# A change to a kernel

A Trainium2 kernel in raw Bass for eight cores. Each change is traced through the code before it is run; then its result is given, and at the end why.

## The inputs

From the reference program:

~~~python
kernel_name = 'mk_audio_tower_d1_tok_aud1d768_r4_ddd79c'
~~~

The reference program's inputs, by name, type and shape, before any split over the cores:

~~~text
x: float32 [8, 120000]
L0_tok_conv_w0: float32 [128, 1, 10]
L0_tok_ln_g0: float32 [128]
L0_tok_ln_b0: float32 [128]
L0_tok_conv_w1: float32 [128, 128, 3]
L0_tok_ln_g1: float32 [128]
L0_tok_ln_b1: float32 [128]
L0_tok_conv_w2: float32 [128, 128, 3]
L0_tok_ln_g2: float32 [128]
L0_tok_ln_b2: float32 [128]
L0_tok_conv_w3: float32 [128, 128, 3]
L0_tok_ln_g3: float32 [128]
L0_tok_ln_b3: float32 [128]
L0_tok_conv_w4: float32 [128, 128, 3]
L0_tok_ln_g4: float32 [128]
L0_tok_ln_b4: float32 [128]
L0_tok_conv_w5: float32 [128, 128, 2]
L0_tok_ln_g5: float32 [128]
L0_tok_ln_b5: float32 [128]
L0_tok_conv_w6: float32 [128, 128, 2]
L0_tok_ln_g6: float32 [128]
L0_tok_ln_b6: float32 [128]
L0_tok_fln_g: float32 [128]
L0_tok_fln_b: float32 [128]
L0_tok_proj_w: float32 [128, 192]
L0_tok_proj_b: float32 [192]
L0_attn_w_qkv: float32 [576, 192]
L0_attn_w_proj: float32 [192, 192]
L0_attn_b_proj: float32 [192]
L0_ffn_gate_weight: float32 [8, 192]
L0_ffn_gate_bias: float32 [8]
L0_ffn_w1: float32 [8, 128, 192]
L0_ffn_w2: float32 [8, 192, 128]
L0_ffn_w3: float32 [8, 128, 192]
L0_ffn_sw1: float32 [128, 192]
L0_ffn_sw2: float32 [192, 128]
L0_ffn_sw3: float32 [128, 192]
~~~

## The kernel

This version passes the check below. Parts that the changes do not touch are left out, as marked.

~~~python
# ... lines 1 to 3 stand in the diff
import concourse.bass as bass
from concourse import mybir
f32 = mybir.dt.float32
f16 = mybir.dt.float16
bf16 = mybir.dt.bfloat16
i32 = mybir.dt.int32
ACT = mybir.ActivationFunctionType
ALU = mybir.AluOpType
AX = mybir.AxisListType
CH = 128
BATCH, POS_ALL = 8, 374
CORES = 8
POS = -(-POS_ALL // CORES)
POS_PAD = POS + 1
SAMPLES = 320
X_ALL = 120000
TAPS = [10, 3, 3, 3, 3, 2, 2]
STEP0 = 4096
LAYER_COLS = [STEP0 >> l for l in range(6)]
STEPS = BATCH * POS_PAD * 64 // STEP0
BN = 6
EPS_SUM = CH * 1e-5
ROOT_CH = math.sqrt(CH)
QUAD, HALF = 4, 2
COLS = 512
XROWS = HALF * TAPS[0] * QUAD
SROWS = 3 * TAPS[0] * QUAD
X_LEN = STEP0 * (STEPS + 2) + 8
FRONT_SIZES = {"mask": XROWS, "chunk_sum": 8, "w0": CH, "w0_rows": QUAD * CH, "take_high": 1}
FRONT_COLS = sum(FRONT_SIZES.values())
FRONT_ENDS = np.cumsum(list(FRONT_SIZES.values())).tolist()
FRONT = {name: slice(end - size, end) for (name, size), end in zip(FRONT_SIZES.items(), FRONT_ENDS)}
MAGIC = float(0x5F1FFFF9)
NEWTON1 = (-0.703952253, 0.703952253 * 2.38924456)
NEWTON2 = (-0.5 * (1 + 3.2e-7), 1.5 * (1 + 3.2e-7))
G0, G1, G2, G3 = range(4)
FIRST = {G0: 1, G1: 1, G2: 1, G3: 2}
LAST = {G0: STEPS, G1: STEPS, G2: STEPS, G3: STEPS + 3}
UNITS = [("L0", 6), ("L0", 7), (G2, 0), (G2, 1), ("L0", 0), ("L0", 1), (G0, 0), ("L0", 2), (G0, 1), ("L0", 3),
         (G1, 0), ("L0", 4), (G1, 1), ("L0", 5), (G3, 0), (G3, 1)]
BEHIND = [1] * 4 + [0] * 12
UNIT = {kind: u for u, kind in enumerate(UNITS)}
BANK = [0, 1, 2, 0, 1, 2, 0, 1, 2, 0, 1, 2, 0, 1, 2, 1]
STAGE = [u % 4 for u in range(16)]
VECTOR_CASTS = [[], [UNIT[G2, 1]], [], [], [UNIT[G3, 0]]]
VECTOR_HIGH = [u for place in VECTOR_CASTS for u in place]
TILES = {G0: [(1, t) for t in range(8)], G1: [(1, t) for t in range(8, 16)],
# ... lines 51 to 62 stand in the diff
    return 0 if kind == "L0" else FIRST[kind]
def last_step(kind):
    return STEPS - 1 if kind == "L0" else LAST[kind]
def active(kind, s):
    return first_step(kind) <= s <= last_step(kind)
def layer_active(layer, s):
    return layer not in TAIL_STEPS or TAIL_STEPS[layer][0] <= s <= TAIL_STEPS[layer][1]
def tiles_of(g, s):
    return [(n, layer, t) for n, (layer, t) in enumerate(TILES[g]) if active(g, s) and layer_active(layer, s)]
def half_tiles(g, s, b):
    return [n for n, _, _ in tiles_of(g, s) if n // 4 == b]
def unit_active(u, s):
    kind, b = UNITS[u]
    return active(kind, s) if kind == "L0" else bool(half_tiles(kind, s, b))
def half_order(s):
    return (1, 0) if s > STEPS else (0, 1)
def halves(g):
    return [(s, b) for s in range(FIRST[g], LAST[g] + 1) for b in half_order(s) if half_tiles(g, s, b)]
def half_count(g, s, b):
    return halves(g).index((s, b)) + 1 if (s, b) in halves(g) else step_count(g, s)
def step_count(g, s):
    return sum(x <= s for x, _ in halves(g))
def halo_made(layer, n):
    kind = HALO_UNIT[layer][0]
    return all(active(kind, s) and layer_active(layer, s) for s in (n - 1, n))
def halo_count(layer, n):
    return sum(halo_made(layer, x) for x in range(n + 1))
def in_order(u, s):
    return ORDER.index((u, s)) + 1
def units_at(n):
    units = [u for u in range(16) if unit_active(u, n - BEHIND[u])]
    return units if n <= STEPS else sorted(units, key=lambda u: (UNITS[u] == (G3, 0), u))
# ... lines 95 to 105 left out
def conv_tower(nc, d, keep):
    lasting, gain_s, WH, WL, H5, M, bias, ones, wt, loads, splits = keep
    ident, gains = lasting[:, 0:128], lasting[:, 128:144]
    ctx = ExitStack()
    with ctx:
        def sb(name, shape, dt=f32):
            return ctx.enter_context(nc.sbuf_tensor(name, shape, dt))
        def ps(name, shape):
            return ctx.enter_context(nc.psum_tensor(name, shape, f32))
        def sem(name):
            return ctx.enter_context(nc.semaphore(name))
# ... lines 117 to 130 left out
        gram = sb("gram", [XROWS, XROWS])
        W0P = sb("w0_stacked", [SROWS, QUAD, CH], f16)
# ... lines 133 to 137 left out
        raw = [sb(f"raw_{n}", list(hi.shape)) for n, (_, hi, _) in enumerate(splits)]
        S = sb("windows_stacked", [SROWS, HALF, COLS], f16)
        H = [sb(f"act{l}", [128, 2, LAYER_COLS[l] + 2], f16) for l in range(5)]
# ... lines 141 to 146 left out
        PT1 = sb("proj_turned1", [128, 128])
        PT2 = sb("proj_turned2", [D2, 128])
        PB1 = sb("proj_b_turned1", [128, BROWS])
        PB2 = sb("proj_b_turned2", [D2, BROWS])
# ... lines 151 to 158 stand in the diff
        consts_in = sem("consts_in")
        w1_in = sem("layer_1_w_in")
        w_in = sem("w_in")
        lasting_in = sem("lasting_in")
# ... lines 163 to 172 left out
        join_in = sem("join_weights_in")
        proj_c = sem("proj_centred_done")
        proj_t = sem("proj_turned_done")
        proj_k = sem("proj_turns_kept")
# ... lines 177 to 190 stand in the diff
        z_ready = sem("z_ready")
        q_ready = sem("q_ready")
        v_ready = sem("v_ready")
        rx_ready = sem("rx_ready")
        r_ready = sem("r_ready")
        xn_done = sem("xn_done")
# ... lines 197 to 204 stand in the diff
        gelu_done = sem("gelu_done")
        high_done = {of: sem(f"high_done_{name}") for of, name in ((True, "vector"), (False, "scalar"))}
        low_done = sem("low_done")
        halo = [sem(f"halo{l}") for l in range(5)]
# ... lines 209 to 211 left out
        def every_target(u):
            kind, k = UNITS[u]
            if kind == "L0":
                return [(0, 1 + COLS * k, 0, COLS)]
            if kind == G0:
                return [(1, 1 + COLS * k, 0, COLS)]
            if kind == G1:
                return [(1, 1 + 1024 + COLS * k, 0, COLS)]
            if kind == G2:
# ... lines 221 to 228 left out
        def high_half(eng, u, n):
            s = n - BEHIND[u]
            eng.wait_ge(gelu_done, in_order(u, s))
            kind, part = UNITS[u]
            reader, at = {"L0": (G0 if part < 4 else G1, s), G0: (G2, s - 1), G1: (G2, s - 1),
                          G2: (G3, s), G3: (G3, s)}[kind]
            if at >= FIRST[reader]:
                half = {G2: 0, G3: 1}.get(kind)
                eng.wait_ge(y_ready[reader], step_count(reader, at) if half is None else half_count(reader, at, half))
# ... lines 238 to 240 left out
            for layer, col, c, cols in unit_target(u, s):
                dst, src = act_cols(layer, 0, col, cols, s), A[STAGE[u]][:, c:c + cols]
# ... lines 243 to 260 left out
        def keep_halo(eng, layer, n, reader, count):
            if not halo_made(layer, n):
                return
            eng.wait_ge(y_ready[reader], count)
            wait_low(eng, UNIT[HALO_UNIT[layer]], n - 1)
            last = LAYER_COLS[layer]
            (nc.vector if n > STEPS else nc.gpsimd).tensor_tensor(
                H[layer][:, :, 0:1], H[layer][:, :, last:last + 1], zeros[:], ALU.add).then_inc(halo[layer], 1)
# ... lines 269 to 277 left out
        def _(sp):
            sp.dma_start(front[:], d["front"]).then_inc(consts_in, 16)
            def load_windows(g):
                for j in range(HALF):
                    for k5 in range(2):
                        p = j * 40 + k5 * 20
                        start = (g + 1) * STEP0 + j * 2048 + k5
                        src = d["x5"][:, start:start + 2048]
                        sp.dma_start(X[p:p + 20, :], src.rearrange("k (q n) -> k q n", q=QUAD)).then_inc(x_in, 16)
            def stack_windows(j, g):
                for part, row in ((0, 0), (0, 80), (1, 40)):
                    if row == 0:
# ... lines 290 to 292 left out
                    sp.dma_start(S[row:row + 40, j, :], XHL[j * 40:j * 40 + 40, part, :]).then_inc(s_in[j], 16)
# ... lines 294 to 300 left out
            def step(n):
                if n <= STEPS:
                    if n >= 1:
                        sp.wait_ge(e_ready, in_order(UNIT["L0", 7], n - 1))
                    stack_windows(1, n - 1)
                if not active("L0", n):
                    return
                sp.wait_ge(e_ready, in_order(UNIT["L0", 3], n))
# ... lines 309 to 316 stand in the diff
                step(n)
                for dst, src, done in later[n * share:(n + 1) * share]:
                    sp.dma_start(dst, src).then_inc(done, 16)
            sp.wait_ge(x_in, 64 * (STEPS + 2))
            for j in range(HALF):
                sp.wait_ge(s_in[j], stacked(j, STEPS - 1))
            sp.wait_ge(later_in, 16 * (len(loads) - JOIN_LOADS))
        @block.tensor
        def _(pe):
            pe.wait_ge(lasting_in, 16)
            pe.wait_ge(w0_centred, 1)
            nc.tensor.transpose(GB[:, 0:TAPS[0]], w0c[:], ident[0:TAPS[0], 0:TAPS[0]]).then_inc(w0_turned, 1)
            pe.wait_ge(w0_expanded, 1)
            nc.tensor.matmul(GB[0:XROWS, 0:XROWS], w0x[:], w0x[:], start=True, stop=True).then_inc(w0_turned, 1)
            pe.wait_ge(w0_expanded, 2)
            def gram_z(g):
# ... lines 333 to 335 left out
                nc.tensor.matmul(GB[0:XROWS, :], gram[:], X[:], start=True, stop=True).then_inc(z_ready, 1)
# ... lines 337 to 342 left out
            def gram_r(g):
                pe.wait_ge(rx_ready, g + 2)
# ... lines 345 to 353 left out
            def conv(g, s, first=0, count=8, begins=None):
# ... lines 355 to 359 left out
                if begins:
                    before, at = {G0: (G3, s - 1), G1: (G2, s - 1), G3: (G0, s), G2: (G1, s)}[g]
                    if step_count(before, at):
                        pe.wait_ge(scaled[before], step_count(before, at))
# ... lines 364 to 367 left out
                for n, layer, t in mine:
                    at = s if g == G2 else s - 1
                    v = {1: UNIT["L0", t // 2], 2: UNIT[(G0, G1)[t // 4 % 2], t // 2 % 2],
                         3: UNIT[G2, t // 2 % 2], 4: UNIT[G3, 0], 5: UNIT[G3, 1]}[layer]
                    if t % 2 == 0:
                        wait_low(pe, v, at)
                    taps = TAPS[layer]
                    w = 3 * (layer - 1)
                    src = H[layer - 1]
# ... lines 377 to 383 left out
                    if n == half_tiles(g, s, n // 4)[-1]:
                        last.then_inc(y_ready[g], 1)
# ... lines 386 to 389 left out
            def turn(g, b, n):
# ... lines 391 to 394 left out
                pe.wait_ge(scaled[g], half_count(g, s, b))
# ... lines 396 to 471 left out
            def turn_projection():
                pe.wait_ge(proj_c, 2)
                pe.wait_ge(xn_done, STEPS + 1)
# ... lines 475 to 478 left out
            def with_qkv(dst, w1, w2, cols):
                nc.tensor.matmul(dst, w1[:], wt["qkv1"][:, cols], start=True, stop=False)
                nc.tensor.matmul(dst, w2[:], wt["qkv2"][:, cols], start=False, stop=True).then_inc(qkv_made, 1)
# ... lines 482 to 487 left out
            turn(G2, 0, n)
            turn(G2, 1, n)
            pe.wait_ge(proj_k, 4)
            with_qkv(join_q, PT1, PT2, slice(0, D))
            conv(G3, n, 0, 4)
            with_qkv(join_bias_q, PB1, PB2, slice(0, D))
            turn(G3, 1, n)
            with_qkv(join_bias_kv, PB1, PB2, slice(D, 3 * D))
            with_qkv(join_kv, PT1, PT2, slice(D, 3 * D))
            turn(G3, 0, n)
            keep_busy(FILL["layer 3 gelu"])
            n = STEPS + 2
            conv(G3, n, 4, 3, begins=True)
            keep_busy(FILL["layer 4 norm"])
            turn(G3, 1, n)
            keep_busy(FILL["layer 4 gelu"])
            n = STEPS + 3
            conv(G3, n, 4, 3, begins=True)
# ... lines 506 to 522 stand in the diff
            def chained(ins):
                done[0] += 1
                ins.then_inc(setup, 1)
                dve.wait_ge(setup, done[0])
            dve.wait_ge(consts_in, 16)
            chained(nc.vector.reduce_sum(w0sum[:], w0, AX.X))
            chained(nc.vector.tensor_scalar(w0sum[:], w0sum[:], -1.0 / CH, None, ALU.mult))
            nc.vector.tensor_tensor(w0c[:], w0, w0sum[:].to_broadcast([TAPS[0], CH]), ALU.add).then_inc(w0_centred, 1)
            chained(nc.vector.reduce_sum(row_sum[:], w0_rows, AX.X))
            nc.vector.tensor_scalar(row_sum[:], row_sum[:], -1.0 / CH, None, ALU.mult).then_inc(row_mean, 1)
            dve.wait_ge(w0_turned, 1)
            nc.vector.tensor_copy(
                w0x[:].rearrange("p (j k q) -> p j k q", j=HALF, q=QUAD),
                GB[:, 0:TAPS[0]].unsqueeze(1).unsqueeze(3).to_broadcast([128, HALF, TAPS[0], QUAD]),
            ).then_inc(w0_expanded, 1)
            dve.wait_ge(w0_turned, 2)
            nc.vector.tensor_tensor(gram[:], GB[0:XROWS, 0:XROWS], mask, ALU.mult).then_inc(w0_expanded, 1)
# ... lines 540 to 559 stand in the diff
                    dve.wait_ge(e_ready, in_order(UNIT["L0", QUAD - 1], 0))
                for j in range(HALF):
                    if g >= 0 and stacked(j, g - 1):
                        dve.wait_ge(s_in[j], stacked(j, g - 1))
                nc.vector.tensor_tensor(XN[:], GB[0:XROWS, :], X[:], ALU.mult).then_inc(xn_done, 1)
                dve.wait_ge(xn_done, g + 2)
# ... lines 566 to 584 stand in the diff
                    return
                before, at = {G0: (G3, s - 1), G3: (G0, s), G1: (G2, s - 1), G2: (G1, s)}[g]
                v = UNIT[before, b]
# ... lines 588 to 628 stand in the diff
                        high_half(dve, u, n)
            gram_q(-1)
            first = slice(0, TAPS[1])
            rest = slice(TAPS[1], 16)
# ... lines 633 to 639 stand in the diff
            chained(nc.vector.tensor_scalar(Wsum[:, first], Wsum[:, first], -1.0 / CH, None, ALU.mult))
            chained(nc.vector.tensor_tensor(W[:, first, :], W[:, first, :],
                                            Wsum[:, first].unsqueeze(2).to_broadcast([128, TAPS[1], CH]), ALU.add))
            chained(nc.vector.tensor_copy(WH[:, first, :], W[:, first, :]))
# ... lines 644 to 668 stand in the diff
                for w, mean, centred in ((wt["proj"], p_mean, Pc), (wt["proj_b"], pb_mean, pbc)):
                    chained(nc.vector.reduce_sum(mean[:], w[:], AX.X))
                    yield
                    chained(nc.vector.tensor_scalar(mean[:], mean[:], -1.0 / D, None, ALU.mult))
                    yield
                    nc.vector.tensor_tensor(centred[:], w[:], mean[:].to_broadcast(list(w.shape)), ALU.add).then_inc(proj_c, 1)
                    yield
                out_bias, low = slice(3 * D, 5 * D), slice(32, BROWS)
                chained(nc.vector.tensor_copy(bias[:, out_bias], wt["out_bias"][:]))
                yield
                nc.vector.tensor_tensor(bias[low, out_bias], wt["out_bias"][low, :], bias[low, out_bias], ALU.subtract)
# ... lines 680 to 717 stand in the diff
            low = slice(32, BROWS)
# ... lines 719 to 728 stand in the diff
            nc.scalar.activation(probe[:, 1:2], probe[:, 0:1], ACT.Gelu)
            act.wait_ge(row_link, 1)
            nc.scalar.activation(row_high[:], w0_rows, ACT.Copy).then_inc(row_link, 1)
            act.wait_ge(w_centred, 1)
            nc.scalar.activation(WH[:, TAPS[1]:, :], W[:, TAPS[1]:, :], ACT.Copy).then_inc(w_high, 1)
            act.wait_ge(lasting_in, 16)
            nc.scalar.activation(gain_s[:], gains[:, 0:8], ACT.Copy, scale=ROOT_CH).then_inc(gains_ready, 1)
            act.wait_ge(gains_ready, 1)
            act.wait_ge(act_zero, 2)
            def gelu(u, n):
                s = n - BEHIND[u]
                act.wait_ge(e_ready, in_order(u, s))
                prev = previous_user(STAGE, u, n)
                if prev:
                    wait_low(act, prev[0], prev[1])
                for layer, _, c, cols in unit_target(u, s):
# ... lines 745 to 750 stand in the diff
                        gelu(u, n)
# ... lines 752 to 764 stand in the diff
                             (PB1[:, 0:BROWS:32], join_turns[:, 256:257].to_broadcast([128, 2])),
                             (PB2[:, 0:BROWS:32], join_turns[0:D2, 257:258].to_broadcast([D2, 2]))):
# ... lines 767 to 774 stand in the diff
                if n == STEPS + 1:
                    act.wait_ge(qkv_made, 1)
                    nc.scalar.activation(M[:, 0:D], join_q, ACT.Copy)
                    act.wait_ge(qkv_made, 2)
                    nc.scalar.activation(bias[:, 0:D], join_bias_q, ACT.Copy).then_inc(bias_rounded, 1)
                    act.wait_ge(qkv_made, 3)
                    nc.scalar.activation(bias[:, D:3 * D], join_bias_kv, ACT.Copy).then_inc(bias_rounded, 1)
                    act.wait_ge(qkv_made, 4)
                    nc.scalar.activation(M[:, D:3 * D], join_kv, ACT.Copy)
# ... lines 784 to 789 stand in the diff
            for t, value in ((ones, 1.0), (PB1, 0.0), (PB2, 0.0)):
# ... lines 791 to 796 stand in the diff
            pool.wait_ge(row_link, 1)
            pool.wait_ge(row_link, 2)
            third = slice(0, SROWS // 3)
            nc.gpsimd.tensor_tensor(w0_low[:], w0_rows[third], row_high[third], ALU.subtract)\
                .then_inc(row_link, 1)
            pool.wait_ge(row_link, 3)
            nc.gpsimd.tensor_tensor(row_high[:], row_high[:], take_high.unsqueeze(2).to_broadcast([SROWS, QUAD, CH]),
# ... lines 804 to 818 stand in the diff
                        keep_halo(pool, 1, n, G2, step_count(G2, n - 1))
                    if kind == (G3, 0):
                        keep_halo(pool, 2, n, G3, step_count(G3, n))
                        keep_halo(pool, 3, n, G3, step_count(G3, n))
# ... lines 823 to 836 stand in the diff
GPOS = POS_PAD // GROUPS
TOK = BATCH * GPOS
NTOK = GROUPS * TOK
# ... lines 840 to 872 left out
def tokens_part(nc, keep, wt, out, S, link, out_left):
# ... lines 874 to 876 left out
    with ctx:
        def sb(name, shape, dt=f32):
            return ctx.enter_context(nc.sbuf_tensor(name, shape, dt))
# ... lines 880 to 893 left out
        VN = [sb(f"values_normed_halves{k}", [TOK, GROUPS, HEADS, VSLOT], f16) for k in range(2)]
        ident16 = sb("ident_f16", [128, 128], f16)
        Q = sb("queries", [GPOS, GROUPS, HEADS, SLOT])
        raw = sb("values_as_they_come", [TOK, GROUPS, D])
# ... lines 898 to 916 left out
        stats = sb("tstats", [TOK, 2, BN])
# ... lines 918 to 934 left out
        def wait_high(eng, n):
            eng.wait_ge(S["ex"], n + 1)
            eng.wait_ge(S["p_high_a" if n in SCALAR_HIGH else "p_high"], sum((u in SCALAR_HIGH) == (n in SCALAR_HIGH) for u in range(n + 1)))
# ... lines 938 to 951 left out
        def pair(banks, g):
            return B[banks[g // 2]][:, g % 2 * D:g % 2 * D + D]
        @block.tensor
        def _(pe):
# ... lines 956 to 958 left out
            def turn(src, bank, width, sem_):
# ... lines 960 to 988 left out
            for at, banks in ((D, (3, 2)), (0, (0, 1))):
                for g in range(GROUPS):
                    o = pair(banks, g)
                    nc.tensor.matmul(o, z[:, g_cols(g)], M[:, D + at:2 * D + at], start=True, stop=False)
                    nc.tensor.matmul(o, ones[:], bias[:, D + at:2 * D + at], start=False, stop=True).then_inc(S["qkv"], 1)
# ... lines 994 to 1028 left out
            for k in range(2):
                pe.wait_ge(S["mask"], k + 1)
                for made in ("vn", "vn_h") if k == 0 else ("vn_r",):
                    pe.wait_ge(S[made], 1)
# ... lines 1033 to 1060 left out
            def mix(g):
                pe.wait_ge(S["v_split"], 2)
                for done, made in (("p_high", False), ("p_high_a", True)):
                    pe.wait_ge(S[done], sum((u in SCALAR_HIGH) == made for u in range(CHUNK * (g + 1))))
                pe.wait_ge(S["p_low_v"], sum(u not in POOL_LOW for u in range(CHUNK * (g + 1))))
                pe.wait_ge(S["p_low_p"], sum(u in POOL_LOW for u in range(CHUNK * (g + 1))))
# ... lines 1067 to 1089 left out
            def out_proj(g):
                pe.wait_ge(S["ot_s"], 2 * (g + 1))
                nc.tensor.matmul(pair(KEPT, g), XT1[:, g_cols(g)], wt["op1"][:], start=False, stop=False)
                nc.tensor.matmul(pair(KEPT, g), XT2[:, g_cols(g)], wt["op2"][:], start=False, stop=(g != 0)).then_inc(S["op"], 1)
# ... lines 1094 to 1102 left out
            for g in range(GROUPS):
                pe.wait_ge(S["xn"], g + 1)
                for bank, width, cols in zip(NORMED_BANKS[g // 2], (128, D2), (slice(0, 128), slice(128, D))):
                    nc.tensor.transpose(B[bank][0:width, g_cols(g % 2)], xn[:, g, cols], ident).then_inc(S["yt"], 1)
# ... lines 1107 to 1156 left out
        def _(act):
            A = nc.scalar.activation
            act.wait_ge(S["e6"], 1)
            A(h6[:].rearrange("c (g b j) -> c b g j", g=GROUPS, b=BATCH),
              B[2][:, 0:NTOK].rearrange("c (b g j) -> c b g j", g=GROUPS, b=BATCH), ACT.Gelu, scale=gain_s[:, 6:7], bias=gains[:, 14:15]).then_inc(S["h6"], 1)
            for g in range(GROUPS):
                act.wait_ge(S["fl_e"], g + 1)
                A(z[:, g_cols(g)], B[FINAL_BANKS[g]][:, 0:TOK], ACT.Identity, scale=gain_s[:, 7:8], bias=gains[:, 15:16]).then_inc(S["z"], 1)
            act.wait_ge(S["tiny"], 1)
            A(tiny[:, 1:2], tiny[:, 0:1], ACT.Exp)
            for bank, some in ((3, slice(0, 2)), (2, slice(2, 3))):
                act.wait_ge(S["qkv"], some.stop)
                o = B[bank][:, 0:(some.stop - some.start) * D].rearrange("p (g c) -> p g c", c=D)
                A(v2[:, some, :], o, ACT.Square).then_inc(S["square"], 1)
                A(raw[:, some, :], o, ACT.Copy).then_inc(S["v_raw"], 1)
            act.wait_ge(S["r2"], 1)
            act.wait_ge(S["padded"], 3)
            for g in range(GROUPS):
                act.wait_ge(S["qkv"], GROUPS + max(g + 1, 2))
                A(K[:, g, :, 0:HD], pair((0, 1), g).rearrange("p (h d) -> p h d", h=HEADS), ACT.Copy,
                  scale=r2[:, g:g + 1]).then_inc(S["k_s"], 1)
            act.wait_ge(S["qkv"], 3 * GROUPS)
            for g in range(GROUPS):
                A(Q[:, g, :, 0:HD], pair((6, 7), g)[0:GPOS, :].rearrange("p (h d) -> p h d", h=HEADS), ACT.Copy,
                  scale=r2[0:GPOS, g:g + 1]).then_inc(S["q_s"], 1)
            act.wait_ge(S["kt"], 1)
            A(KT[0][:], B[0][:, 0:NTOK], ACT.Copy).then_inc(S["kt_s"], 1)
            act.wait_ge(S["vn_f"], 1)
            A(VN[0][:].rearrange("p g h d -> p (g h) d")[:, :, HD:2 * HD], vn[:], ACT.Copy).then_inc(S["vn_h"], 1)
            for c in range(1, CHUNKS):
                act.wait_ge(S["kt"], c + 1)
                A(KT[c][:], B[c][:, 0:NTOK], ACT.Copy).then_inc(S["kt_s"], 1)
            act.wait_ge(S["qt"], 1)
            for h in range(CHUNK):
                A(QB[:, :, h, :], B[7][:, 0:GROUPS * CHUNKS * GPOS].rearrange("p (n q) -> p n q", q=GPOS), ACT.Copy,
                  scale=wt["slots"][:, h:h + 1]).then_inc(S["qb"], 1)
            for k, p in VT_SCALAR:
                act.wait_ge(S["vt"], 3 * k + p + 1)
                A(VT[k][:, 2 * p:2 * p + 2, :], turned_values(k, p), ACT.Copy).then_inc(S["vt_s"], 1)
            for n in range(len(UNITS_VV)):
# ... lines 1197 to 1201 left out
                if n in SCALAR_HIGH:
                    A(unit_weights(0, n), scores, ACT.Exp, scale=0.25).then_inc(S["p_high_a"], 1)
                A(Pf[n % len(Pf)], scores, ACT.Exp, scale=0.25).then_inc(S["ex"], 1)
                for k, rows in enumerate((128, 64)):
                    if n == QX_AT[k]:
                        act.wait_ge(S["s0in"], k + 1)
                        A(S0[0:rows, k, :], S0[0:rows, k, :], ACT.Exp, scale=0.25).then_inc(S["ex0"], 1)
                if n == QW_AT:
                    for g in range(GROUPS):
                        act.wait_ge(S["p0t"], max(g + 1, 2))
                        A(P[0][:, g, :, 0:GPOS], query_weights_turned(g), ACT.Copy).then_inc(S["p0_high"], 1)
            A(tiny[:, 1:2], tiny[:, 0:1], ACT.Sigmoid)
            for g in range(GROUPS):
                act.wait_ge(S["ot"], 2 * (g + 1))
                A(XT1[:, g_cols(g)], B[MIXED_BANKS[g]][:, 0:TOK], ACT.Copy).then_inc(S["ot_s"], 1)
                A(XT2[:, g_cols(g)], B[MIXED_BANKS[g]][0:D2, TOK:2 * TOK], ACT.Copy).then_inc(S["ot_s"], 1)
            for n, some in enumerate((slice(0, 2), slice(2, 3))):
                cols, wide = slice(some.start * TOK, some.stop * TOK), slice(0, (some.stop - some.start) * TOK)
                act.wait_ge(S["yt"], 2 * some.stop)
                A(YH[:, cols], B[NORMED_BANKS[n][0]][:, wide], ACT.Copy).then_inc(S["yh"], 1)
                A(YS[0:D2, cols], B[NORMED_BANKS[n][1]][0:D2, wide], ACT.Copy).then_inc(S["yh"], 1)
            act.wait_ge(S["xn"], GROUPS)
            for n, some in enumerate((slice(0, 2), slice(2, 3))):
                A(h0[:, some, :], B[KEPT[n]][:, 0:(some.stop - some.start) * D].rearrange("p (g d) -> p g d", d=D), ACT.Copy).then_inc(S["h0"], 1)
# ... lines 1226 to 1233 left out
        def _(dve):
            v = nc.vector
            count = [0]
            def chained(ins):
                count[0] += 1
                ins.then_inc(link, 1)
                dve.wait_ge(link, count[0])
            def rsqrt(source, n, low=None, eps=None, factor=1.0, dst=None, done=None):
                x, y0, xy, a, y1 = (t[:, 0:n] for t in rt)
                y1 = y1 if dst is None else dst
# ... lines 1244 to 1257 left out
            squares = halves[:, :, 2]
# ... lines 1259 to 1266 left out
            v.tensor_tensor(TA[:], B[0][:, 0:NTOK].rearrange("p (g c) -> p g c", g=GROUPS),
                            r[:, 0:GROUPS].unsqueeze(2).to_broadcast([TOK, GROUPS, CH]), ALU.mult).then_inc(S["t6"], 1)
# ... lines 1269 to 1290 left out
            v.tensor_tensor(vn[:], raw[:].rearrange("p g (h d) -> p (g h) d", h=HEADS),
                            r.unsqueeze(2).to_broadcast([TOK, GROUPS * HEADS, HD]), ALU.mult).then_inc(S["vn_f"], 1)
            dve.wait_ge(S["vn_f"], 1)
            first, second = (VN[k][:].rearrange("p g h d -> p (g h) d") for k in range(2))
            high, low = first[:, :, 0:HD], first[:, :, 2 * HD:3 * HD]
            chained(v.tensor_copy(high, vn[:]))
            v.tensor_tensor(low, vn[:], high, ALU.subtract).then_inc(S["vn"], 1)
# ... lines 1298 to 1300 left out
            v.tensor_copy(second[:, :, HD:2 * HD], low).then_inc(S["vn_r"], 1)
# ... lines 1302 to 1312 left out
            def query_weights_low(g):
                dve.wait_ge(S["p0_high"], max(g + 1, 2))
                v.tensor_tensor(P[1][:, g, :, 0:GPOS], query_weights_turned(g), P[0][:, g, :, 0:GPOS], ALU.subtract).then_inc(S["p0_low"], 1)
# ... lines 1316 to 1341 left out
            def normed_low(n, some):
                cols, wide = slice(some.start * TOK, some.stop * TOK), slice(0, (some.stop - some.start) * TOK)
# ... lines 1344 to 1378 left out
            def before(x, k, n, order, pairs):
                shape = [TOK, GROUPS, n, n]
# ... lines 1381 to 1414 left out
        def _(pool):
# ... lines 1416 to 1446 left out
        def _(sp):
# ... lines 1448 to 1451 left out
JOIN_LOADS = 5
WEIGHTS = {
# ... lines 1454 to 1458 left out
def audio_tower(nc, d, out):
    ctx = ExitStack()
    with ctx:
        def sb(name, shape, dt=f32):
            return ctx.enter_context(nc.sbuf_tensor(name, shape, dt))
        S = {n: ctx.enter_context(nc.semaphore("s_" + n)) for n in TOKEN_SIGNALS}
        link = ctx.enter_context(nc.semaphore("token_link"))
# ... lines 1466 to 1468 left out
        WH = sb("conv_w_high", [128, 16, CH], f16)
        WL = sb("conv_w_low", [128, 16, CH], f16)
        M = sb("proj_qkv", [128, 3 * D])
# ... lines 1472 to 1475 left out
        src = {
# ... lines 1477 to 1481 left out
        loads = [(wt[n][:], src[n]) for n in WEIGHTS]
        splits = []
        for n, shape in SPLIT.items():
            for part, rows in (("a", 128), ("b", D2))[:1 if n == "w2" else 2]:
                hi = sb(f"w_{n}{part}_high", [128, *shape], f16)
                lo = sb(f"w_{n}{part}_low", [rows, *shape], f16)
                wt[f"{n}{part}h"], wt[f"{n}{part}l"] = hi, lo
                srcs = [(0, d[n][0:128])] if part == "a" else [(0, d[n][128:D]), (D2, d[n][128:D])]
# ... lines 1490 to 1493 left out
def layout(inputs):
# ... lines 1495 to 1529 left out
    place = np.arange(TOK)[:, None] % GPOS == np.arange(GPOS)[None, :]
    near_v = np.concatenate([place, np.where(place, 0.0, -VV_FAR)], axis=1).astype(np.float32)
    earlier = np.tril(np.ones((EXPERTS, EXPERTS), np.float32), -1).reshape(1, -1)
    made = {
# ... lines 1534 to 1542 left out
    made = {k: np.ascontiguousarray(a) for k, a in made.items()}
# ... lines 1544 to 1558 left out
~~~

## The check

Each version is built for the chip and then run in the instruction-level simulator with its race detector on. The run must end, and the outputs must be finite and agree with the reference within bounds. A version can fail by a data race, a semaphore race, a deadlock, NaN or inf, wrong values, a read of memory that it has not written, or a refusal by the build. The simulator fills memory that was never written with NaN and refuses most reads of bytes that still belong to an earlier tile.

## Change 1, to the kernel above

~~~diff
--- before.py
+++ after.py
@@ -1,3 +1,4 @@
+import itertools
 import math
 from contextlib import ExitStack
 import numpy as np
@@ -51,12 +52,14 @@
          G2: [(2, t) for t in range(8)],
          G3: [(3, t) for t in range(4)] + [(4, 0), (4, 1), (5, 0)]}
 YPAIR = {G0: 0, G1: 1, G3: 0, G2: 1}
-SPLIT_STEPS = {STEPS + 1: [0, 1, 2, 3, 4], STEPS + 2: [5, 6]}
-JOIN_STEP, JOIN_GROUPS, JOIN_AT = 2, (G0, G1), (2,)
+SPLIT_STEPS = {2: [0, 1, 2], 3: [3], 4: [4], 5: [5], 6: [6]}
+SPLIT_EXPERTS = 3
+SPLIT_BEHIND = [("L0", 7), ("L0", 1), (G0, 1), (G1, 0), ("L0", 5)]
+JOIN_STEP = 4
 FILL = {"layer 3 gelu": 8, "layer 4 norm": 6, "layer 4 gelu": 6, "layer 5 norm": 6, "layer 5 gelu": 6,
         "layer 6 norm": 10, "layer 6 gelu": 2, "last norm": 12, "experts norm": 8, "experts input": 4}
-GRAM_OPS, GRAM_FROM = 7, 3
-EARLY_OPS = 2
+ROOT_BEFORE = {("L0", 6): (G2, 1), (G2, 0): (G0, 0), (G0, 0): (G1, 0), ("L0", 3): (G3, 0)}
+GRAM_ROOT_BEFORE = ("L0", 5)
 TAIL_STEPS = {3: (2, STEPS + 1), 4: (3, STEPS + 2), 5: (4, STEPS + 3)}
 HALO_UNIT = [("L0", 7), (G1, 1), (G2, 1), (G3, 0), (G3, 1)]
 def first_step(kind):
@@ -151,8 +154,12 @@
         zeros = sb("zeros", [128, 2, 1], f16)
         A = [sb(f"gelu{k}", [128, COLS]) for k in range(4)]
         T = [sb(f"scaled{k}", [128, 8, CH]) for k in range(2)]
-        stats = sb("stats", [128, 4, BN])
-        rs = {k: [sb(f"rsqrt_{k}_{n}", [128, w]) for n in range(5)] for k, w in (("g", 8), ("x", 32))}
+        stats = [sb(f"stats{g}", [128, 4, BN]) for g in range(4)]
+        padded = [sb(f"padded_squares{g}", [128, 8]) for g in range(4)]
+        roots = [sb(f"one_over_root{g}", [128, 8]) for g in range(4)]
+        power = sb("minus_half", [128, 32])
+        gram_squares = sb("window_squares", [128, 32])
+        gram_roots = sb("window_roots", [128, 32])
         Y = [ps(f"Y{k}", [128, 8, CH]) for k in range(2)]
         E = [ps(f"E{k}", [128, COLS]) for k in range(3)]
         GB = ps("gram_bank", [128, COLS])
@@ -177,14 +184,13 @@
         qkv_made = sem("proj_qkv_made")
         bias_cleared = sem("bias_buffers_cleared")
         bias_rounded = sem("bias_high_done")
-        raw_in = sem("raw_in")
+        raw_in = [sem(f"raw_in{n}") for n in range(len(splits))]
         mean_ready = sem("conv_w_mean_ready")
         row_mean = sem("w0_rows_mean_ready")
         first_weights = sem("layer_1_weights_ready")
         probe_zero = sem("table_probe_zero")
         split_high = sem("split_high_done")
         tail_low = sem("tail_low_done")
-        tail_link = sem("tail_link")
         row_link = sem("w0_rows_link")
         w_centred = sem("conv_w_centred")
         w_high = sem("conv_w_high_done")
@@ -197,8 +203,12 @@
         xhl_done = sem("xhl_done")
         s_in = [sem(f"s_in{j}") for j in range(HALF)]
         xhigh = sem("xhigh_done")
-        gram_link = sem("gram_link")
-        link = {g: sem(f"norm_link{g}") for g in range(4)}
+        gram_summed = sem("gram_summed")
+        gram_rooted = sem("gram_rooted")
+        summed = {g: sem(f"stats_ready{g}") for g in range(4)}
+        rooted = {g: sem(f"root_ready{g}") for g in range(4)}
+        power_set = sem("minus_half_set")
+        eps_added = sem("eps_added")
         y_ready = {g: sem(f"y_ready{g}") for g in range(4)}
         scaled = {g: sem(f"scaled{g}") for g in range(4)}
         e_ready = sem("e_ready")
@@ -309,8 +319,8 @@
                 stack_windows(0, n)
                 sp.wait_ge(xn_done, n + 2)
                 load_windows(n + 1)
-            later = [(dst, src, join_in) for dst, src in loads[:JOIN_LOADS]]
-            later += [(w[row:row + src.shape[0]], src, raw_in) for w, (srcs, _, _) in zip(raw, splits) for row, src in srcs]
+            later = [(w[row:row + src.shape[0]], src, raw_in[n]) for n, (w, (srcs, _, _)) in enumerate(zip(raw, splits)) for row, src in srcs]
+            later += [(dst, src, join_in) for dst, src in loads[:JOIN_LOADS]]
             later += [(dst, src, later_in) for dst, src in loads[JOIN_LOADS:]]
             share = -(-len(later) // STEPS)
             for n in range(STEPS + 1):
@@ -506,17 +516,21 @@
             keep_busy(FILL["layer 5 norm"])
             turn(G3, 1, n)
             keep_busy(FILL["layer 5 gelu"])
-        def rsqrt_ops(tiles, source, n, at=0):
-            x, y0, xy, a, y1 = (t[:, at:at + n] for t in tiles)
-            v = nc.vector
-            yield lambda: v.tensor_scalar(x, source, 0.0, EPS_SUM, ALU.max, ALU.add)
-            yield lambda: v.tensor_scalar(y0.bitcast(i32), x.bitcast(i32), -0.5, MAGIC, ALU.mult, ALU.add)
-            yield lambda: v.tensor_tensor(xy, x, y0, ALU.mult)
-            yield lambda: v.scalar_tensor_tensor(a, xy, NEWTON1[0], y0, ALU.mult, ALU.mult)
-            yield lambda: (v.scalar_tensor_tensor(y0, a, NEWTON1[1], y0, ALU.add, ALU.mult),
-                           v.scalar_tensor_tensor(xy, a, NEWTON1[1], xy, ALU.add, ALU.mult))[-1]
-            yield lambda: v.scalar_tensor_tensor(a, xy, NEWTON2[0], y0, ALU.mult, ALU.mult)
-            yield lambda: v.scalar_tensor_tensor(y1, a, NEWTON2[1], y0, ALU.add, ALU.mult)
+        def every_square(g, wide):
+            squares = stats[g][:].rearrange("p a (t x) -> p (a t) x", x=3)[:, :, 2]
+            return squares[:, wide]
+        def root_places(g, s):
+            places = [n for n, _, _ in tiles_of(g, s)]
+            return slice(places[0] // 4 * 4, places[-1] // 4 * 4 + 4)
+        def root_pieces(g, s):
+            whole = s <= STEPS and (g, s) != (G2, STEPS)
+            if whole:
+                return [(root_places(g, s), [b for b in range(2) if half_tiles(g, s, b)])]
+            return [(slice(4 * b, 4 * b + 4), [b]) for b in half_order(s) if half_tiles(g, s, b)]
+        def every_piece(g):
+            return [(s, wide, bs) for s in range(FIRST[g], LAST[g] + 1) for wide, bs in root_pieces(g, s)]
+        def root_count(g, s, b):
+            return [n + 1 for n, (at, _, bs) in enumerate(every_piece(g)) if at == s and b in bs][0]
         @block.vector
         def _(dve):
             done = [0]
@@ -540,20 +554,14 @@
             def gram_q(g):
                 dve.wait_ge(z_ready, g + 2)
                 nc.vector.tensor_tensor(Q[:], GB[0:XROWS, :], X[:], ALU.mult).then_inc(q_ready, 1)
-            def gram_rsqrt_ops(g):
+            def gram_sum(g):
                 dve.wait_ge(v_ready, g + 2)
-                base = GRAM_OPS * (g + 1)
-                for n, op in enumerate(rsqrt_ops(rs["x"], GB[:, 0:32], 32)):
-                    if n:
-                        dve.wait_ge(gram_link, base + n)
-                    yield op().then_inc(gram_link, 1)
-                dve.wait_ge(gram_link, base + GRAM_OPS)
-                r = rs["x"][4][:].rearrange("p (a q) -> p a q", q=QUAD).unsqueeze(2)
+                nc.vector.tensor_scalar(gram_squares[:], GB[:, 0:32], 0.0, EPS_SUM, ALU.max, ALU.add).then_inc(gram_summed, 1)
+            def gram_expand(g):
+                dve.wait_ge(gram_rooted, g + 2)
+                r = gram_roots[:].rearrange("p (a q) -> p a q", q=QUAD).unsqueeze(2)
                 nc.vector.tensor_copy(RX[:].rearrange("p (a k q) -> p a k q", k=TAPS[0], q=QUAD),
                                       r.to_broadcast([128, 4 * HALF, TAPS[0], QUAD])).then_inc(rx_ready, 1)
-            def gram_rsqrt(g):
-                for _ in gram_rsqrt_ops(g):
-                    pass
             def gram_scale(g):
                 dve.wait_ge(r_ready, g + 2)
                 if g == 0:
@@ -566,19 +574,19 @@
                 nc.vector.tensor_copy(XHL[:, 0, :], XN[:]).then_inc(xhigh, 1)
                 dve.wait_ge(xhigh, g + 2)
                 nc.vector.tensor_tensor(XHL[:, 1, :], XN[:], XHL[:, 0, :], ALU.subtract).then_inc(xhl_done, 1)
-            every_square = stats[:].rearrange("p a (t x) -> p (a t) x", x=3)[:, :, 2]
-            norm_links = {g: [0] for g in range(4)}
-            def statistics(g, s, places, links, count):
+            def statistics(g, s, b):
+                places = half_tiles(g, s, b)
+                if not places:
+                    return
+                dve.wait_ge(y_ready[g], half_count(g, s, b))
                 y = Y[YPAIR[g]]
                 for p in sorted({n // 2 for n in places}):
                     if 2 * p + 1 in places:
                         pair = y[:, 2 * p:2 * p + 2, :].rearrange("p t c -> p c t")
                     else:
                         pair = y[:, 2 * p, :].unsqueeze(2).to_broadcast([128, CH, 2])
-                    made = nc.vector.bn_stats(stats[:, p, :], pair)
-                count[0] += 1
-                made.then_inc(links, 1)
-                dve.wait_ge(links, count[0])
+                    made = nc.vector.bn_stats(stats[g][:, p, :], pair)
+                made.then_inc(summed[g], 1)
             def scale(g, s, b):
                 places = half_tiles(g, s, b)
                 if not places:
@@ -588,41 +596,11 @@
                 before = [x for x in ORDER if x[0] == v and x[1] <= at]
                 if before:
                     dve.wait_ge(e_ready, in_order(*before[-1]))
+                dve.wait_ge(rooted[g], root_count(g, s, b))
                 p = slice(places[0], places[-1] + 1)
                 nc.vector.tensor_tensor(T[YPAIR[g]][:, p, :], Y[YPAIR[g]][:, p, :],
-                                        rs["g"][4][:, p].unsqueeze(2).to_broadcast([128, len(places), CH]),
+                                        roots[g][:, p].unsqueeze(2).to_broadcast([128, len(places), CH]),
                                         ALU.mult).then_inc(scaled[g], 1)
-            def first_statistics(g, s):
-                dve.wait_ge(y_ready[g], half_count(g, s, 0))
-                statistics(g, s, half_tiles(g, s, 0), link[g], norm_links[g])
-            def norm(g, s, and_gram=False, begun=False):
-                if not begun and half_tiles(g, s, 0):
-                    first_statistics(g, s)
-                if half_tiles(g, s, 1):
-                    dve.wait_ge(y_ready[g], half_count(g, s, 1))
-                    statistics(g, s, half_tiles(g, s, 1), link[g], norm_links[g])
-                gram = gram_rsqrt_ops(s) if and_gram else iter(())
-                for n, op in enumerate(rsqrt_ops(rs["g"], every_square, 8)):
-                    norm_links[g][0] += 1
-                    op().then_inc(link[g], 1)
-                    if n >= GRAM_FROM:
-                        next(gram, None)
-                    if g in JOIN_GROUPS and s >= JOIN_STEP and n in JOIN_AT:
-                        next(join, None)
-                    dve.wait_ge(link[g], norm_links[g][0])
-                for b in range(2):
-                    scale(g, s, b)
-                    next(gram, None)
-                for _ in gram:
-                    pass
-            def norm_half_ops(g, s, b, links, made):
-                dve.wait_ge(y_ready[g], half_count(g, s, b))
-                statistics(g, s, half_tiles(g, s, b), links, made)
-                for op in rsqrt_ops(rs["g"], every_square[:, 4 * b:4 * b + 4], 4, 4 * b):
-                    made[0] += 1
-                    op().then_inc(links, 1)
-                    yield
-                    dve.wait_ge(links, made[0])
             def cast(place, n):
                 for u in VECTOR_CASTS[place]:
                     if unit_active(u, n - BEHIND[u]):
@@ -633,7 +611,8 @@
             dve.wait_ge(w_in, 16)
             chained(nc.vector.reduce_sum(Wsum[:, rest], W[:, rest, :], AX.X))
             nc.vector.tensor_scalar(Wsum[:, rest], Wsum[:, rest], -1.0 / CH, None, ALU.mult).then_inc(mean_ready, 1)
-            gram_rsqrt(-1)
+            gram_sum(-1)
+            gram_expand(-1)
             gram_scale(-1)
             dve.wait_ge(w1_in, 16)
             chained(nc.vector.reduce_sum(Wsum[:, first], W[:, first, :], AX.X))
@@ -644,25 +623,38 @@
             nc.vector.tensor_tensor(WL[:, first, :], W[:, first, :], WH[:, first, :], ALU.subtract).then_inc(first_weights, 1)
             def step(n):
                 if active(G2, n - 1):
-                    norm(G2, n - 1, begun=True)
+                    statistics(G2, n - 1, 1)
+                    for b in range(2):
+                        scale(G2, n - 1, b)
                 cast(0, n)
-                if active(G0, n):
-                    norm(G0, n)
-                cast(1, n)
-                if active(G1, n):
-                    norm(G1, n)
-                cast(2, n)
+                for place, g in ((1, G0), (2, G1)):
+                    if active(g, n):
+                        for b in range(2):
+                            statistics(g, n, b)
+                        if n >= JOIN_STEP:
+                            next(join, None)
+                        for b in range(2):
+                            scale(g, n, b)
+                    cast(place, n)
                 if active("L0", n):
                     gram_q(n)
                 if active(G3, n):
-                    norm(G3, n, active("L0", n))
-                elif active("L0", n):
-                    gram_rsqrt(n)
+                    for b in range(2):
+                        statistics(G3, n, b)
+                if n >= JOIN_STEP:
+                    next(join, None)
+                if active("L0", n):
+                    gram_sum(n)
+                if active(G3, n):
+                    for b in range(2):
+                        scale(G3, n, b)
+                if active("L0", n):
+                    gram_expand(n)
                 cast(3, n)
                 if active("L0", n):
                     gram_scale(n)
                 if active(G2, n) and n < STEPS:
-                    first_statistics(G2, n)
+                    statistics(G2, n, 0)
                 cast(4, n)
             def centre_projection():
                 dve.wait_ge(join_in, 16 * JOIN_LOADS)
@@ -680,38 +672,26 @@
             join = centre_projection()
             for n in range(STEPS + 1):
                 step(n)
-            def finish(u, n, between=iter(())):
+            def finish(u, n):
                 if UNITS[u] == (G3, 0):
                     keep_halo(dve, 3, n, G3, half_count(G3, n, 1))
                 if UNITS[u] == (G3, 1):
                     keep_halo(dve, 4, n, G3, half_count(G3, n, 1))
                 if vector_high(u, n - BEHIND[u]):
                     high_half(dve, u, n)
-                    next(between, None)
                 low_half(dve, u, n)
-                next(between, None)
             n = STEPS + 1
             for _ in join:
                 pass
-            other_links = [0]
-            first = norm_half_ops(G2, n - 1, 0, link[G2], norm_links[G2])
-            second = norm_half_ops(G2, n - 1, 1, tail_link, other_links)
-            for _ in first:
-                next(second)
-            scale(G2, n - 1, 0)
-            for _ in second:
-                pass
-            scale(G2, n - 1, 1)
-            early = norm_half_ops(G3, n, 1, link[G3], norm_links[G3])
-            for _ in range(EARLY_OPS):
-                next(early)
-            finish(UNIT[G2, 0], n, early)
-            finish(UNIT[G2, 1], n, early)
-            for _ in early:
-                pass
+            for b in range(2):
+                statistics(G2, n - 1, b)
+            for b in range(2):
+                scale(G2, n - 1, b)
+            statistics(G3, n, 1)
+            finish(UNIT[G2, 0], n)
             scale(G3, n, 1)
-            for _ in norm_half_ops(G3, n, 0, link[G3], norm_links[G3]):
-                pass
+            finish(UNIT[G2, 1], n)
+            statistics(G3, n, 0)
             scale(G3, n, 0)
             finish(UNIT[G3, 1], n)
             finish(UNIT[G3, 0], n)
@@ -719,10 +699,10 @@
             dve.wait_ge(bias_rounded, 2)
             for cols, row in ((slice(D, 3 * D), join_bias_kv), (slice(0, D), join_bias_q)):
                 nc.vector.tensor_tensor(bias[low, cols], row[low], bias[low, cols], ALU.subtract)
-            norm(G3, n + 1)
-            finish(UNIT[G3, 1], n + 1)
-            norm(G3, n + 2)
-            finish(UNIT[G3, 1], n + 2)
+            for at in (n + 1, n + 2):
+                statistics(G3, at, 1)
+                scale(G3, at, 1)
+                finish(UNIT[G3, 1], at)
         @block.scalar
         def _(act):
             act.wait_ge(probe_zero, 1)
@@ -745,6 +725,10 @@
                     ins = nc.scalar.activation(A[STAGE[u]][:, c:c + cols], E[BANK[u]][:, c:c + cols], ACT.Gelu,
                                                scale=gain_s[:, layer:layer + 1], bias=gains[:, 8 + layer:9 + layer])
                 ins.then_inc(gelu_done, 1)
+            def split(n):
+                for k in SPLIT_STEPS.get(n, []):
+                    act.wait_ge(raw_in[k], 16 * len(splits[k][0]))
+                    nc.scalar.activation(splits[k][1][:], raw[k][:], ACT.Copy).then_inc(split_high, 1)
             def step(n):
                 for u in range(16):
                     if unit_active(u, n - BEHIND[u]):
@@ -752,13 +736,11 @@
                     v, at = (u - 1, n) if u else (15, n - 1)
                     if v not in VECTOR_HIGH and unit_active(v, at - BEHIND[v]):
                         high_half(act, v, at)
+                    if UNITS[u] == ("L0", 7):
+                        split(n)
             for n in range(STEPS + 1):
                 step(n)
             high_half(act, 15, STEPS)
-            def split(n):
-                act.wait_ge(raw_in, 16 * sum(len(srcs) for srcs, _, _ in splits))
-                for k in SPLIT_STEPS.get(n, []):
-                    nc.scalar.activation(splits[k][1][:], raw[k][:], ACT.Copy).then_inc(split_high, 1)
             act.wait_ge(proj_t, 1)
             act.wait_ge(bias_cleared, 3)
             for dst, src in ((PT1[:], join_turns[:, 0:128]), (PT2[:], join_turns[0:D2, 128:256]),
@@ -767,8 +749,6 @@
                 nc.scalar.activation(dst, src, ACT.Copy).then_inc(proj_k, 1)
             for n in range(STEPS + 1, STEPS + 4):
                 for u in units_at(n):
-                    if UNITS[u] == (G3, 1):
-                        split(n)
                     gelu(u, n)
                     if not vector_high(u, n - BEHIND[u]):
                         high_half(act, u, n)
@@ -784,6 +764,7 @@
         @block.gpsimd
         def _(pool):
             nc.gpsimd.memset(probe[:], 0.0).then_inc(probe_zero, 1)
+            nc.gpsimd.memset(power[:], -0.5).then_inc(power_set, 1)
             for layer in range(5):
                 nc.gpsimd.memset(H[layer][:, :, 0:1], 0.0)
             nc.gpsimd.memset(H5[:, :, (STEPS + 2) * 128:], 0.0)
@@ -791,6 +772,7 @@
                 nc.gpsimd.memset(t[:], value).then_inc(bias_cleared, 1)
             nc.gpsimd.memset(zeros[:], 0.0).then_inc(act_zero, 2)
             pool.wait_ge(act_zero, 2)
+            pool.wait_ge(power_set, 1)
             pool.wait_ge(row_mean, 1)
             nc.gpsimd.tensor_tensor(w0_rows, w0_rows, row_sum[:].unsqueeze(2).to_broadcast([SROWS, QUAD, CH]), ALU.add)\
                 .then_inc(row_link, 1)
@@ -804,15 +786,50 @@
                                     ALU.mult).then_inc(row_link, 1)
             pool.wait_ge(row_link, 4)
             nc.gpsimd.tensor_tensor(W0P[:], w0_rows, row_high[:], ALU.add).then_inc(w0_stacked, 1)
+            def gram_root(g):
+                pool.wait_ge(gram_summed, g + 2)
+                if g >= 0:
+                    pool.wait_ge(rx_ready, g + 1)
+                nc.gpsimd.tensor_tensor(gram_roots[:], gram_squares[:], power[:], ALU.pow).then_inc(gram_rooted, 1)
+            padded_count = [0]
+            def root(g, s):
+                if not active(g, s):
+                    return
+                for wide, bs in root_pieces(g, s):
+                    pool.wait_ge(summed[g], max(half_count(g, s, b) for b in bs))
+                    nc.gpsimd.tensor_scalar(padded[g][:, wide], every_square(g, wide), 0.0, EPS_SUM, ALU.max, ALU.add)\
+                        .then_inc(eps_added, 1)
+                    padded_count[0] += 1
+                    pool.wait_ge(eps_added, padded_count[0])
+                    nc.gpsimd.tensor_tensor(roots[g][:, wide], padded[g][:, wide], power[:, wide], ALU.pow).then_inc(rooted[g], 1)
+            gram_root(-1)
             rest = slice(TAPS[1], 16)
             pool.wait_ge(mean_ready, 1)
             nc.gpsimd.tensor_tensor(W[:, rest, :], W[:, rest, :], Wsum[:, rest].unsqueeze(2).to_broadcast([128, 16 - TAPS[1], CH]),
                                     ALU.add).then_inc(w_centred, 1)
             pool.wait_ge(w_high, 1)
             nc.gpsimd.tensor_tensor(WL[:, rest, :], W[:, rest, :], WH[:, rest, :], ALU.subtract).then_inc(weights_ready, 1)
+            def split_low(k, cols):
+                _, hi, lo = splits[k]
+                p = lo.shape[0]
+                pool.wait_ge(split_high, k + 1)
+                nc.gpsimd.tensor_tensor(lo[:, cols], raw[k][0:p, cols], hi[0:p, cols], ALU.subtract)
+            def split_pieces(n):
+                for k in SPLIT_STEPS.get(n, []):
+                    wide = splits[k][1].shape[1]
+                    for first in range(0, wide, SPLIT_EXPERTS):
+                        yield k, slice(first, min(first + SPLIT_EXPERTS, wide))
             def step(n):
-                for u in units_at(n):
-                    kind = UNITS[u]
+                pieces = split_pieces(n)
+                for u, kind in enumerate(UNITS):
+                    if kind in ROOT_BEFORE:
+                        g, behind = ROOT_BEFORE[kind]
+                        if (g, n - behind) != (G2, STEPS):
+                            root(g, n - behind)
+                    if kind == GRAM_ROOT_BEFORE and active("L0", n):
+                        gram_root(n)
+                    if not unit_active(u, n - BEHIND[u]):
+                        continue
                     if kind == ("L0", 0):
                         keep_halo(pool, 0, n, G0, step_count(G0, n))
                     if kind == (G0, 0):
@@ -823,14 +840,16 @@
                     if kind == (G3, 1):
                         keep_halo(pool, 4, n, G3, step_count(G3, n))
                     low_half(pool, u, n)
+                    if kind in SPLIT_BEHIND:
+                        for piece in itertools.islice(pieces, 1):
+                            split_low(*piece)
+                for piece in pieces:
+                    split_low(*piece)
             for n in range(STEPS + 1):
                 step(n)
-            for n in sorted(SPLIT_STEPS):
-                for k in SPLIT_STEPS[n]:
-                    _, hi, lo = splits[k]
-                    p = lo.shape[0]
-                    pool.wait_ge(split_high, k + 1)
-                    nc.gpsimd.tensor_tensor(lo[:], raw[k][0:p], hi[0:p], ALU.subtract)
+            root(G2, STEPS)
+            for s in range(STEPS + 1, STEPS + 4):
+                root(G3, s)
 D = 192
 D2 = D - 128
 GROUPS = 3
~~~

### Trace

1. The diff in order.
   - `itertools` is imported. `SPLIT_STEPS` moves the splits to steps 2 to 6, `JOIN_STEP` becomes 4, and `ROOT_BEFORE` and `GRAM_ROOT_BEFORE` are new.
   - SBUF: the single `stats` becomes `stats[g]`. `padded[g]`, `roots[g]`, `power`, `gram_squares` and `gram_roots` are new, and the `rs` tiles go.
   - Semaphores: `raw_in[n]`, `gram_summed`, `gram_rooted`, `summed[g]`, `rooted[g]`, `power_set` and `eps_added` arrive. `tail_link`, `gram_link` and `link` go.
   - SP: split loads are issued before the join loads.
   - DVE: the Newton operations go, while `statistics`, `gram_sum`, `gram_expand` and `scale` remain, the last with a `rooted` wait. The tail is rewritten.
   - ACT: `split(n)` runs behind ("L0", 7).
   - Pool: it sets `power`, computes roots by `ALU.pow`, and performs the split lows in pieces.

2. Constants. `POS` is 47 and `POS_PAD` is 48, so `STEPS` = 8·48·64/4096 = 6. `TAIL_STEPS` is {3: (2,7), 4: (3,8), 5: (4,9)}. G3 runs over steps 2 to 9, with places 0-3 for layer 3, 4-5 for layer 4 and 6 for layer 5.

3. Can `power` be read before it is written? The memset increments `power_set` and Pool waits for 1 before its first pow. All operands of the pows are SBUF fp32, so the ban on GpSimd touching PSUM is respected: `gram_sum` moves `GB` into `gram_squares` on DVE first. Closed.

4. Is the `padded` write ordered before its pow on Pool? The Trainium skill's GPSIMD page says program order is no barrier between Q7 cores. Here `pool.wait_ge(eps_added, padded_count[0])` stands between them, and the count rises by one per piece. Closed by that wait.

5. Gram handshake. At g = -1, `gram_sum` raises `gram_summed` to 1, `gram_root` waits for 1 and raises `gram_rooted` to 1, and `gram_expand` waits for 1. At g = 0, the root waits for `gram_summed` 2 and `rx_ready` 1, so the previous expansion has read `gram_roots`. The next `gram_sum` comes after an expand that waited for the root, so `gram_squares` is free. At g = 5 the values are 7 and 6. Closed.

6. Can DVE overwrite `stats[g]` while Pool reads it? `scale(g, s, b)` waits for `rooted[g]` at `root_count`, and the next statistics for that g follow it on DVE. For G2 at step n, `statistics(G2, n, 0)` follows both scales of n-1. For G3 at s = 7, half 0 writes pairs 0-1 while the piece read is `slice(4, 8)`. Different bytes, and the counts follow `half_order`, (7,1) before (7,0).

7. Is there a cycle in the root order? Pool at step n does root(G2, n-1), lows L0 6 and 7, root(G0, n), lows G2 0 and 1, L0 0 and 1, root(G1, n), low G0 0, L0 2, G0 1, root(G3, n), L0 3. G1's convolution needs L0 4..7 of n-1, finished before root(G1). Low G2 1 needs `cast(1)`, which needs root(G0), already issued. G3 needs G2 and G3 lows of n-1, also earlier. `gram_sum` precedes `scale(G3)`, as the gram operations preceded it before. No cycle appears in the printed lines; parts of PE's step are left out.

8. Does a split or join wait on a load issued too late? Seven splits use separate semaphores, with one source for an "a" part and two for a "b" part, so 10 sources for three a/b pairs and w2's "a". Join loads then take indices 10-14. With `share` at least 4 they are issued by SP's n = 3, which waits only for `xn_done` 5, made by DVE in step 3, before the join begins in step 4. `WEIGHTS` is left out, but the names used in the code make more than nine loads. The split entries are issued earlier still. Closed on that count.

9. Which `stats[g]` bytes does `root` read, and who wrote them? `root_places` rounds outward: `slice(places[0] // 4 * 4, places[-1] // 4 * 4 + 4)`. G0, G1 and G2 have eight places in every step from 1, so pairs 0-3 are written.
   - G3, s = 2: places are 0..3 and the slice is 0:4. Statistics write pairs 0 and 1. Matched.
   - G3, s = 3: layer 4 is active and layer 5 is not (it starts at 4). Places are 0..5, so the slice is `0 : 5 // 4 * 4 + 4` = 0:8. Half 1 has places [4, 5], so `sorted({n // 2 ...})` is [2] and `bn_stats` writes only `stats[3][:, 2, :]`.
   - The read of `squares[:, 0:8]` includes columns 6 and 7, which are elements 2 and 5 of `stats[3][:, 3, :]`.

10. Does anything write `stats[3][:, 3, :]` before s = 3? The first writer is `statistics(G3, 4, 1)`, when place 6 is active and the broadcast pair fills both columns. Pool's opening memsets cover `probe`, `power`, `H`, `H5`, `ones`, `PB1`, `PB2` and `zeros`; none covers stats. In the former version the one shared `stats` had been filled at pairs 0-3 by G0 at step 1, so its eight-wide read was of old but written numbers. Splitting the buffer per g removes that writer.

11. What does that read do? `tensor_scalar(padded[3][:, 0:8], ..., 0.0, EPS_SUM, ALU.max, ALU.add)` takes NaN fill in columns 6-7. The pow then writes `roots[3][:, 6:8]`. `scale(G3, 3, 1)` uses only `p = slice(4, 6)`, and s = 4 rewrites all eight columns, so no output depends on them. The fault is therefore the read itself, possibly with NaN on the way; whether max absorbs NaN is not stated by the Trainium skill.

12. The tail. At s = 7, 8 and 9 half 1 reads 4:8. At s = 9 only place 6 is rewritten; pair 2 holds earlier numbers, which are finite. `scale(G3, 7, 1)` reads the second 2 KiB bank of `Y[0]` while the half-0 convolution writes the first, so there is no bank conflict.

13. Weighing. The handshakes, order and loads hold on the printed lines. The read in steps 9 and 10 occurs on every schedule, in step 3. The forecast is a read of never-written SBUF in `root(G3, 3)`, with NaN on the way as its second form; a simulator that let unused columns pass would let the version through.

Verdict before the run: it reads memory that it has not written, or goes out of bounds (chance of passing: 27 in 100).

### Result

The version read memory that it had not written, or went out of bounds.

~~~text
RuntimeError: Attempt to read data for sbuf tensor stats3 (id: 89) accessed memory that's partially uninitialized
~~~

## Trying a fix

Steps 9 and 10 found this. `stats3` is `stats[G3]`; the uninitialized part is pair 3, since `root_places(G3, 3)` rounds places 0..5 up to 0:8. The repair must end the slice at the last written pair, 0:6; clearing the buffer would only hide an over-wide read.

~~~diff
--- before.py
+++ after.py
@@ -522,5 +522,5 @@
         def root_places(g, s):
             places = [n for n, _, _ in tiles_of(g, s)]
-            return slice(places[0] // 4 * 4, places[-1] // 4 * 4 + 4)
+            return slice(places[0] // 4 * 4, places[-1] // 2 * 2 + 2)
         def root_pieces(g, s):
             whole = s <= STEPS and (g, s) != (G2, STEPS)
~~~

`root(G3, 3)` now reads columns 0:6, all written by `bn_stats`; eight places, or seven, still give 0:8, and four give 0:4. The fixed 4:8 pieces in the tail come after step 4, which fills pair 3. No semaphore count changes, and `scale(G3, 3, 1)` needs only roots 4:6. The risk is a second fault that the early stop hid: a race or a wait in left-out lines, or the precision of the new pow. Chance of passing: 77 in 100.

The patched version passed the check.

The run confirms that the slice ending at the last written pair removes the read, and that no hidden fault fails the check; it was not run on a chip. The patch cures the fault: `roots[G3]` is computed over 0:6 at step 3, with no added wait and no part of the change given up. The forecast's feared race, wait or precision loss did not show.

## Why change 1 failed

The rule that decides the case is that an elementwise instruction such as this `tensor_scalar` may not read SBUF before it is written, even in columns whose results nobody uses. It comes from the check and the message. Before the change one shared `stats` served all groups, and the eight places of G0 and G1 had filled it. On a chip the unwritten columns reach only `padded[3][:, 6:8]` and `roots[3][:, 6:8]`, so by the code no output changes (not run).

The trace in hindsight. Steps 9 and 10 decided it. The result settles step 13's doubt whether unused columns would pass: they do not. Two clauses are false, and neither changes the verdict. Step 8 says that SP's n = 3 "waits only for `xn_done` 5"; the printed `step` of SP also waits on `e_ready`, for ("L0", 7) of step 2 and for ("L0", 3) of step 3. Step 7 says that the gram operations preceded `scale(G3)` before; with `GRAM_FROM` = 3 only the first four of the seven did, and the others ran after the first `scale`. Step 8's 10 sources stand by its own counts (three pairs give 9, the lone "a" gives 1), but `SPLIT` is left out, so which names pair up is inferred. Step 8 also says that the names used in the code make more than nine loads; the printed code uses only eight names of `wt` outside the splits (`proj`, `proj_b`, `qkv1`, `qkv2`, `out_bias`, `slots`, `op1`, `op2`), so that count is not shown. Step 8's `WEIGHTS` size and step 7's PE order rested on left-out lines; the patched version's pass showed no deadlock there.

To carry over. When one shared scratch tile is split into a tile per group, check every read rounded wider than its writes, at the first step where the active range is partial: another group's writes may have been what filled the extra columns.
